# A change to a kernel

A Trainium2 kernel in raw Bass. Each change is traced through the code before it is run; then its result is given, and at the end why.

## The inputs

From the reference program:

~~~python
kernel_name = 'mk_decoder_postln_d1_seqx_r4_2d93b8'
~~~

The reference program's inputs, by name, type and shape:

~~~text
x: float32 [4, 1024, 256]
ctx_1024: float32 [4, 64, 256]
mask_1x1xSxS2_bk1: bool [1, 1, 1024, 64]
L0_attn_Wq: float32 [256, 256]
L0_attn_bq: float32 [256]
L0_attn_Wk: float32 [256, 256]
L0_attn_bk: float32 [256]
L0_attn_Wv: float32 [256, 256]
L0_attn_bv: float32 [256]
L0_attn_Wo: float32 [256, 256]
L0_attn_bo: float32 [256]
L0_xattn_w_q: float32 [256, 256]
L0_xattn_w_k: float32 [256, 256]
L0_xattn_w_v: float32 [256, 256]
L0_xattn_w_o: float32 [256, 256]
L0_ffn_w_gate: float32 [1024, 256]
L0_ffn_w_up: float32 [1024, 256]
L0_ffn_w_down: float32 [256, 1024]
~~~

## The kernel

This version passes the check below. Parts that the changes do not touch are left out, as marked.

~~~python
from contextlib import ExitStack
import concourse.bass as bass
from concourse import mybir
F32 = mybir.dt.float32
BF16 = mybir.dt.bfloat16
U8 = mybir.dt.uint8
ALU = mybir.AluOpType
ACT = mybir.ActivationFunctionType
AX = mybir.AxisListType
P = 128
BANK = 512
NBANK = 8
# ... lines 13 to 15 left out
ROUND = 1.5 * 2.0 ** 23
NEG = -1e30
OFF = -2.0 ** 100
Q_PART = [0, 0, 1, 1, 0, 2]
# ... lines 20 to 26 stand in the diff
           ("y2T", (1, 0)): 2, ("y2T", (1, 1)): 2, ("o2", 7): 0, ("xqT", (1, 1)): 1, ("down", 7): 2}
# ... lines 28 to 34 stand in the diff
class Signal:
    def __init__(self, sem, setup, per):
        self.sem, self.setup, self.per = sem, setup, per
    def at(self, b, n):
        return n if b is None else b * self.per + (self.setup + n)
class Unit:
    def __init__(self, kind, idx, taker, nbank=1, beside=False):
        self.kind, self.idx, self.taker, self.nbank, self.beside = kind, idx, taker, nbank, beside
        self.maxima, self.bank = [], None
class Plan:
    def __init__(self, units):
        pos, owner, self.count = 0, [None] * NBANK, {"act": 0, "dve": 0}
        self.beside = [u for u in units if u.beside]
        self.units, self.made = [u for u in units if not u.beside], 0
        self.find = {(u.kind, u.idx): u for u in units}
        for u in self.beside + self.units:
            self.made += 1
            u.ready = self.made
            u.free = {"act": 0, "dve": 0}
            if u.kind != "down" and not u.beside:
# ... lines 55 to 58 left out
            for k in range(u.bank, u.bank + u.nbank) if u.bank is not None else []:
                if owner[k] is not None:
# ... lines 61 to 64 left out
def decoder_layer(nc, x, ctx, mask, Wq, bq, Wk, bk, Wv, bv, Wo, bo, Xq, Xk, Xv, Xo, Wgate, Wup, Wdown, out):
    NB, T, C = x.shape
    TK = ctx.shape[1]
    H = 16
    D = C // H
    F = Wgate.shape[0]
    TB, CC, FC = T // P, C // P, F // P
    HG = 4
    NG = H // HG
    HC = P // D
    QC = T // BANK
    TH = BANK // P
    KR = len(Q_PART) * D
# ... lines 78 to 89 stand in the diff
    def ctx_units():
        return [Unit("k2", e, "dve") for e in range(CC)] + [Unit("v2", 0, "dve")]
    def prologue_units():
        units = projected(False) + [Unit("v", t, "dve") for t in range(TB)]
# ... lines 94 to 97 left out
    def batch_units(following):
        units = projected(True) if following else []
        for h in range(QC):
            units += [Unit("yT", (c, h), "act") for c in range(CC)]
            units += [Unit("o", t, "dve") for t in range(h * TH, (h + 1) * TH)]
        v_units = [Unit("v", t, "dve") for t in range(TB)] if following else []
# ... lines 104 to 109 left out
        for p, m in zip(range(H // 2), maxima(1)):
            units += [Unit("score2", (p, 0), "act"), m]
        units += [Unit("max2T", 1, "dve")]
        pv2 = [(g, h) for h in range(QC) for g in range(NG)]
        for n, (g, h) in enumerate(pv2):
# ... lines 115 to 122 left out
        units += [Unit("xqT", (c, 0), "act") for c in range(CC)]
        for t in range(TB + LAG_D):
            if t == TH:
                units += [Unit("xqT", (c, 1), "act") for c in range(CC)]
# ... lines 127 to 130 left out
            if following and t == TB - 2:
                units += [Unit("ctxT", 0, "act")]
            if following and t == TB:
# ... lines 134 to 137 left out
    prologue, whole, final = Plan(prologue_units()), Plan(batch_units(True)), Plan(batch_units(False))
    pv2_order = [u.idx for u in whole.units if u.kind == "pv2"]
    steps = []
    for g in range(NG):
        for c in range(QC):
            kbs = (c + 1) * BANK // P
            for kb in range(kbs):
                off = max(0, kb * P - c * BANK)
                steps.append((g, c, kb, off, kb * P >= c * BANK, kb == 0, kb == kbs - 1))
    NS = len(steps)
    SPG = NS // NG
    ends = [n for n, s in enumerate(steps) if s[6]]
    diag_count = [sum(s[4] for s in steps[:n + 1]) for n in range(NS)]
    max_units = []
    for qb in range(TB):
        w = (qb + 1) * P
        if w <= BANK:
            n = 1 if BANK // w == 3 else BANK // w
            max_units += [(qb, 0, w, list(range(h, min(h + n, HG))), True) for h in range(0, HG, n)]
        else:
            for h in range(HG):
                max_units += [(qb, 0, BANK, [h], False), (qb, BANK, w - BANK, [h], True)]
    NM = len(max_units)
    stream = [(g, i) for g in range(NG) for i in range(NM)]
    first_maxima, late = stream[:EARLY_MAXIMA], stream[EARLY_MAXIMA:]
    early = list(first_maxima)
    next_work = [[early.pop(0) for _ in range(PACE_NEXT.get(n, 0))] for n in range(NS + 3)]
    for u in whole.units:
# ... lines 166 to 172 left out
    assert SETUP_MAXIMA % SETUP_MAX_BANKS == 0
    max_work = []
    for g, c, kb, off, diag, first, last in steps:
        n = PACE_STEP[off] if len(max_work) >= PACE_FROM else 0
        max_work.append(late[:n])
        late = late[n:]
    EARLY = EARLY_MAXIMA // NM
# ... lines 180 to 186 stand in the diff
        for n in range(NS + 3):
            turn += [("max", m) for m in max_work[n]] if n < NS else []
            turn += [("early", m) for m in next_work[n] if plan.beside]
            turn += [("pre", u) for u in pre_work[n] if plan.beside] if n < NS else []
# ... lines 191 to 193 left out
        bank, before = {}, {}
        for n, (kind, what) in enumerate(turn):
# ... lines 196 to 200 left out
    def setup_bank(n):
        banks = NBANK - MAX_BANK if n < SETUP_MAXIMA else SETUP_MAX_BANKS
        return NBANK - banks + n % banks, max(0, n - banks + 1)
    bank_turns(whole)
# ... lines 205 to 211 stand in the diff
        wq, wk, wv, wo = (sb(f"w_{n}", [P, CC, C]) for n in "qkvo")
        xw = [sb(f"xw_{n}", [P, CC, C]) for n in "qkvo"]
        gateT, upT = sb("gateT", [P, CC, F], BF16), sb("upT", [P, CC, F], BF16)
        downT = sb("downT", [P, FC, C], BF16)
# ... lines 216 to 222 stand in the diff
        pick = sb("pick", [H, H, TK], BF16)
        headmask = sb("headmask", [P, HC])
        half = sb("half", [P, TH])
        round_c, unround_c = sb("round_c", [P, 1]), sb("unround_c", [P, 1])
        wsum, wmean, wscale = sb("wsum", [P, 3]), sb("wmean", [P, 3]), sb("wscale", [P, 3])
        wdq = sb("wdq", [P, 3])
        xt = sb("xt", [P, TB, C])
        y = sb("y", [P, TB, C])
        xT = sb("xT", [P, CC, T])
        ctx_t = sb("ctx_t", [P, C])
        ctxT = sb("ctxT", [P, CC, P])
        k2 = sb("k2", [P, CC, HC, TK])
        k2h = sb("k2h", [P, CC, HC, TK], BF16)
        v2 = sb("v2", [P, H // 2, 2, DV])
        q_stack, k_stack = sb("q_stack", [P, H, T], BF16), sb("k_stack", [P, H, T], BF16)
        v_aug = sb("v_aug", [P, TB, H, DV])
        probs = sb("probs", [P, 3, HG, BANK])
        o_sb = sb("o_sb", [P, 2, BANK])
# ... lines 241 to 244 left out
        shift2 = sb("shift2", [P, TB, H], BF16)
        shift2T = sb("shift2T", [P, T], BF16)
# ... lines 247 to 251 left out
        some_parts = sb("some_parts", [P, 2, 3, BANK], BF16)
        region = sb("region", [P, 2 * CC * T])
        CT = CC * T
        probs_f = probs[:].rearrange("p s h q -> p (s h q)")
        def view(at, n, dt=F32):
            v = probs_f[:, at:at + n]
            return v.bitcast(dt) if dt != F32 else v
        x_next = region[:, 0:CT].rearrange("p (t c) -> p t c", t=TB)
        full = region[:, CT:CT + 2 * BANK].rearrange("p (n q) -> p n q", n=2)
        rests = region[:, CT + 2 * BANK:CT + 4 * BANK].rearrange("p (n q) -> p n q", n=2)
        part_n = 3 * BANK // 2
        parts = [some_parts[:, n, :, :] for n in range(2)]
        parts += [region[:, n * part_n:(n + 1) * part_n].bitcast(BF16).rearrange("p (i q) -> p i q", i=3) for n in range(2)]
        turned = region[:, CT:2 * CT].rearrange("p (c t) -> p c t", c=CC)
# ... lines 266 to 272 stand in the diff
        xqT = view(5 * F, CT // 2, BF16).rearrange("p (c t) -> p c t", c=CC)
        raw = [xt[:].rearrange("p t c -> p (t c)"), view(0, CT), view(4 * F, CT)]
        xraw = [view(2 * F + n * CC * C, CC * C) for n in range(4)]
        mask_h = shift2T[:, 0:TB * TK]
        mask_raw = shift2T[:, TB * TK:TB * TK * 3 // 2].bitcast(U8)
        ps = st.enter_context(nc.psum_tensor("ps", [P, NBANK, BANK], F32))
# ... lines 279 to 282 left out
        def sem(name, setup=0, per=0):
            return Signal(st.enter_context(nc.semaphore(name)), setup, per)
        kq_loaded = sem("kq_loaded")
# ... lines 286 to 290 left out
        consts_ready = sem("consts_ready")
# ... lines 292 to 297 left out
        x_loaded = sem("x_loaded", 0, 16)
# ... lines 299 to 302 left out
        unit_ready = sem("unit_ready", prologue.made, whole.made)
        act_taken = sem("act_taken", prologue.count["act"], whole.count["act"])
        dve_taken = sem("dve_taken", prologue.count["dve"], whole.count["dve"])
        high_ready = sem("high_ready", 0, NP)
# ... lines 307 to 314 stand in the diff
        shift_turned = sem("shift_turned", 0, NG)
        shift_loaded = sem("shift_loaded", 0, 16 * HG * NG)
        scores_ready = sem("scores_ready", 0, 2 * NS)
        probs_ready = sem("probs_ready", 0, 2 * NS)
        probs_masked = sem("probs_masked", 0, diag_count[-1])
        mask_begun = st.enter_context(nc.semaphore("mask_begun"))
        pv_done = sem("pv_done", 0, NS)
        o_copied = sem("o_copied", 0, NG * QC)
        o_turned = sem("o_turned", 0, NG * QC)
        rden_ready = sem("rden_ready", 0, 2 * NG * QC)
        y_ready = sem("y_ready", 0, NG * QC)
        aggregate_begun = st.enter_context(nc.semaphore("aggregate_begun"))
        stats_made = sem("stats_made", 0, 3 * QC)
        stats_ready = sem("stats_ready", 0, 3 * QC)
        veps_ready = sem("veps_ready", 0, 3 * QC)
        rstd_ready = sem("rstd_ready", 0, 3 * QC)
        normed = sem("normed", 0, 3 * TB)
        dve_small = sem("dve_small", 0, 2 * QC + 2 * TB)
        x_scaled = sem("x_scaled", 0, QC)
        x_rounded = sem("x_rounded", 0, QC)
        dq_ready = sem("dq_ready", 0, QC)
        dq_d_ready = sem("dq_d_ready", 0, TB)
        hid_scaled = sem("hid_scaled", 0, TB)
        hid_rounded = sem("hid_rounded", 0, TB)
        stored = sem("stored", 16, 16)
# ... lines 340 to 372 stand in the diff
                sp.dma_start(dst.rearrange("p (c n) -> p c n", c=CC),
                             src.rearrange("(c p) n -> p c n", p=P)).then_inc(xw_loaded.sem, 16)
            for r in range(2):
                sp.dma_start(ctx_t[r * TK:(r + 1) * TK, :], ctx[0]).then_inc(ctx_loaded.sem, 16)
            sp.dma_start(mask_raw.rearrange("p (t k) -> p t k", k=TK),
                         mask[0, 0].rearrange("(t p) k -> p t k", p=P)).then_inc(xw_loaded.sem, 16)
            sp.dma_start(bo_b[:], bo.partition_broadcast(P)).then_inc(wo_loaded.sem, 16)
            sp.dma_start(wo[:], Wo.rearrange("(c p) n -> p c n", p=P)).then_inc(wo_loaded.sem, 16)
# ... lines 381 to 414 stand in the diff
        @block.gpsimd
        def _(pool):
            n_const = [0]
            def made(ins):
                n_const[0] += 1
                ins.then_inc(pool_ready.sem, 1)
                pool.wait_ge(pool_ready.sem, n_const[0])
            for t in (ident, ident_h):
                made(pool.memset(t[:], 0.0))
                made(pool.affine_select(out=t[:], in_=t[:], compare_op=ALU.not_equal, fill=1.0, base=0,
                                        pattern=[[-1, P]], channel_multiplier=1))
            made(pool.memset(round_c[:], ROUND))
            made(pool.memset(unround_c[:], -ROUND))
            made(pool.memset(ones[:], 1.0))
            made(pool.memset(causal[:], 0.0))
            made(pool.affine_select(out=causal[:], in_=causal[:], compare_op=ALU.is_ge, fill=NEG, base=0,
                                    pattern=[[-1, P]], channel_multiplier=1))
            made(pool.memset(off_id[:], 0.0))
            made(pool.affine_select(out=off_id[:], in_=off_id[:], compare_op=ALU.not_equal, fill=OFF, base=0,
                                    pattern=[[0, HC], [-1, TK]], channel_multiplier=1))
            made(pool.memset(pick[:], 0.0))
            made(pool.affine_select(out=pick[:], in_=pick[:], compare_op=ALU.not_equal, fill=1.0, base=0,
                                    pattern=[[-1, H], [0, TK]], channel_multiplier=1))
            made(pool.memset(headmask[:], 1.0))
            made(pool.affine_select(out=headmask[:], in_=headmask[:], compare_op=ALU.is_ge, fill=0.0, base=0,
                                    pattern=[[-D, HC]], channel_multiplier=1))
# ... lines 441 to 447 stand in the diff
            pool.memset(v2[TK:P, :, 1, D:DV], 1.0).then_inc(consts_ready.sem, 1)
            def batch(b):
                for n, (g, c, kb, off, diag, first, last) in enumerate(steps):
                    if diag:
# ... lines 452 to 460 left out
                            pool.wait_ge(res_loaded.sem, res_loaded.at(b, 16))
                        pool.tensor_tensor(xt[:, t, :], xt[:, t, :], bo_b[:], ALU.add).then_inc(biased.sem, 1)
                for i in range(3 * QC):
                    half_t = slice((i % QC) * TH, (i % QC + 1) * TH)
# ... lines 465 to 471 stand in the diff
        def _(pe):
            def turn(u, src, blocks=range(TH)):
                c, h = u.idx
                for i in blocks:
                    mm = pe.transpose(ps[:, u.bank, i * P:(i + 1) * P], src[:, h * TH + i, c * P:(c + 1) * P], ident[:])
                return mm
            def project(k, w, src, e, h, rows=range(CC)):
                for d in rows:
                    mm = pe.matmul(ps[:, k, :], w[:, d, e * P:(e + 1) * P],
                                   src[:, d, h * BANK:(h + 1) * BANK], start=(d == 0), stop=(d == CC - 1))
                return mm
            def project_tokens(u, w, src):
                for d in range(CC):
                    mm = pe.matmul(ps[:, u.bank, 0:C], src[:, d, u.idx * P:(u.idx + 1) * P], w[:, d, :],
                                   start=(d == 0), stop=(d == CC - 1))
                return mm
            def make(b, bt, plan, u, part=None):
                kind, k, find = u.kind, u.bank, plan.find
                rows = range(CC) if part is None else range(part * CC // 2, (part + 1) * CC // 2)
                blocks = range(TH) if part is None else range(part * TH // 2, (part + 1) * TH // 2)
# ... lines 492 to 495 left out
                if kind == "xT" and b is None:
# ... lines 497 to 499 left out
                    if part != 1:
                        pe.wait_ge(x_loaded.sem, x_loaded.at(b, 16))
                    mm = turn(u, x_next, blocks)
# ... lines 503 to 509 stand in the diff
                    else:
                        pe.wait_ge(act_taken.sem, act_taken.at(b, turned_x.taken))
                    mm = project(k, (wk, wq)[t], xT, e, h, rows)
                elif kind == "v":
                    if b is None and u.idx == 0:
                        pe.wait_ge(v_loaded.sem, 32)
                    mm = project_tokens(u, wv, xT)
                elif kind == "ctxT":
                    pe.wait_ge(ctx_loaded.sem, ctx_loaded.at(bt, 32))
                    for d in range(CC):
                        mm = pe.transpose(ps[:, k, d * P:(d + 1) * P], ctx_t[:, d * P:(d + 1) * P], ident[:])
                elif kind == "k2":
                    pe.wait_ge(act_taken.sem, act_taken.at(b, find["ctxT", 0].taken))
                    for d in range(CC):
                        mm = pe.matmul(ps[:, k, 0:TK], xw[1][:, d, u.idx * P:(u.idx + 1) * P], ctxT[:, d, 0:TK],
                                       start=(d == 0), stop=(d == CC - 1))
                elif kind == "v2":
                    for d in range(CC):
                        mm = pe.matmul(ps[:, k, 0:C], ctxT[:, d, :], xw[2][:, d, :],
                                       start=(d == 0), stop=(d == CC - 1))
                elif kind == "xwT":
                    pe.wait_ge(xw_loaded.sem, 80)
                    src = xraw[u.idx].rearrange("p (c n) -> p c n", c=CC)
                    for d in range(CC):
                        for e in range(CC):
                            at = d * C + e * P
                            mm = pe.transpose(ps[:, k, at:at + P], src[:, e, d * P:(d + 1) * P], ident[:])
# ... lines 537 to 541 left out
                elif kind == "wsum":
                    pe.wait_ge(wsum_ready.sem, 3)
                    mm = pe.matmul(ps[:, k, 0:3], ones[:], wsum[:], start=True, stop=True)
                elif kind == "wT":
                    n, d = u.idx
                    pe.wait_ge(tern_ready.sem, n + 1)
                    src = raw[n].rearrange("p (f d) -> p f d", f=FC)
                    for f in range(FC):
                        mm = pe.transpose(two_banks(k)[:, f * P:(f + 1) * P], src[:, f, d * P:(d + 1) * P], ident[:])
                elif kind == "wdT":
                    pe.wait_ge(tern_ready.sem, 3)
                    src = raw[2].rearrange("p (o f) -> p o f", o=CC)
                    for f in range(FC):
                        mm = pe.transpose(two_banks(k)[:, f * P:(f + 1) * P], src[:, u.idx, f * P:(f + 1) * P], ident[:])
                elif kind == "yT":
                    pe.wait_ge(y_ready.sem, y_ready.at(b, NG * QC))
                    mm = turn(u, y)
                elif kind == "o":
                    pe.wait_ge(act_taken.sem, act_taken.at(b, find["yT", (CC - 1, u.idx // TH)].taken))
# ... lines 561 to 564 left out
                elif kind == "q2":
                    pe.wait_ge(act_taken.sem, act_taken.at(b, find["x1T", (CC - 1, u.idx[1])].taken))
                    mm = project(k, xw[0], turned, *u.idx)
                elif kind == "max2":
                    t, e = u.idx
                    pe.wait_ge(act_taken.sem, act_taken.at(b, find["q2", (e, t // TH)].taken))
# ... lines 571 to 574 left out
                elif kind == "max2T":
                    h = u.idx
                    pe.wait_ge(dve_taken.sem, dve_taken.at(b, find["max2", ((h + 1) * TH - 1, CC - 1)].taken))
                    for i in range(TH):
                        mm = pe.transpose(bank_h(k)[0:H, i * P:(i + 1) * P], shift2[:, h * TH + i, :], ident_h[:])
                elif kind == "score2":
                    p, h = u.idx
                    pe.wait_ge(dve_taken.sem, dve_taken.at(b, find["max2T", h].taken))
                    e, i = 2 * p // HC, 2 * p % HC
                    q = slice(h * BANK, (h + 1) * BANK)
# ... lines 585 to 588 left out
                    mm = pe.matmul(ps[:, k, :], pick[:, 2 * p:2 * p + 2, :].rearrange("p h k -> p (h k)"),
                                   shift2T[0:H, q], start=False, stop=True)
                elif kind == "pv2":
                    g, h = u.idx
                    pe.wait_ge(act_taken.sem, act_taken.at(b, find["score2", (2 * g + 1, h)].taken))
# ... lines 594 to 597 left out
                elif kind == "turn2":
                    n = pv2_order.index(u.idx)
                    pe.wait_ge(act_taken.sem, act_taken.at(b, find["pv2", u.idx].taken))
                    for i in range(TH):
                        mm = pe.transpose(ps[:, k, i * P:(i + 1) * P], o_sb[:, n % 2, i * P:(i + 1) * P], ident[:])
                elif kind == "y2T":
                    pe.wait_ge(dve_taken.sem, dve_taken.at(b, find["turn2", (NG - 1, u.idx[1])].taken))
                    mm = turn(u, y)
                elif kind == "o2":
                    pe.wait_ge(act_taken.sem, act_taken.at(b, find["y2T", (CC - 1, u.idx // TH)].taken))
                    mm = project_tokens(u, xw[3], turned)
                elif kind == "xqT":
                    c, h = u.idx
                    pe.wait_ge(x_rounded.sem, x_rounded.at(b, h + 1))
                    mm = turn(u, xqr)
                elif kind in ("gate", "up"):
                    pe.wait_ge(act_taken.sem, act_taken.at(b, find["xqT", (CC - 1, u.idx // TH)].taken))
                    w = gateT if kind == "gate" else upT
                    for f in range(F // BANK):
                        for d in range(CC):
                            mm = pe.matmul(ps[:, k + f, :], xqT[:, d, u.idx * P:(u.idx + 1) * P],
                                           w[:, d, f * BANK:(f + 1) * BANK], start=(d == 0), stop=(d == CC - 1))
# ... lines 620 to 624 left out
                elif kind == "down":
                    side_free(b, plan, u)
                    pe.wait_ge(act_taken.sem, act_taken.at(b, find["hT", u.idx].taken))
                    for f in range(FC):
                        mm = pe.matmul(ps[:, k, 0:C], hT[:, u.idx % 2, f, :], downT[:, f, :],
                                       start=(f == 0), stop=(f == FC - 1))
                if part != 0:
                    mm.then_inc(unit_ready.sem, 1)
# ... lines 633 to 637 left out
                    pe.wait_ge(max_taken.sem, max_taken.at(bm, g * NM + i + 1))
                if kind in ("pre", "down"):
                    pe.wait_ge(dve_taken.sem, dve_taken.at(b, before.taken))
            def max_unit(b, bt, plan, g, i):
# ... lines 642 to 649 stand in the diff
                        pe.wait_ge(max_taken.sem, max_taken.at(bt, EARLY_MAXIMA))
                    bank = plan.side_bank[g, i]
                else:
                    bank, taken = setup_bank(n)
                    if taken:
                        pe.wait_ge(max_taken.sem, taken)
                for j, hl in enumerate(heads):
                    h = g * HG + hl
                    mm = pe.matmul(ps[:, bank, j * w:(j + 1) * w], q_stack[0:KR, h, qb * P:(qb + 1) * P],
                                   k_stack[0:KR, h, k0:k0 + w], start=True, stop=not diag)
# ... lines 660 to 663 left out
            def scores(b, n, pair):
# ... lines 665 to 668 left out
                for i in range(2):
                    h = g * HG + 2 * pair + i
                    mm = pe.matmul(ps[:, 2 * pair + i, 0:BANK - off], k_stack[0:SH + 1, h, kb * P:(kb + 1) * P],
                                   q_stack[0:SH + 1, h, c * BANK + off:(c + 1) * BANK], start=True, stop=True)
                mm.then_inc(scores_ready.sem, 1)
            def outputs(b, n):
# ... lines 675 to 678 left out
                if first and g > 0:
                    pe.wait_ge(y_ready.sem, y_ready.at(b, (g - 1) * QC + c + 1))
                for i in range(HG):
                    mm = pe.matmul(ps[DV * i:DV * (i + 1), 4 + c, off:BANK], v_aug[:, kb, g * HG + i, :],
                                   probs[:, n % 3, i, 0:BANK - off], start=first, stop=last)
                mm.then_inc(pv_done.sem, 1)
            def attention(b, plan):
                pe.wait_ge(act_taken.sem, act_taken.at(b, 0))
                pe.wait_ge(dve_taken.sem, dve_taken.at(b, 0))
                for n in range(NS + 3):
                    work = list(max_work[n]) if n < NS else []
# ... lines 690 to 693 left out
                    if n < NS:
                        if n % SPG == 0:
                            g = n // SPG
# ... lines 697 to 699 left out
                        halved = plan.beside and not max_work[n] and not next_work[n]
# ... lines 701 to 706 left out
                    if 1 <= n <= NS:
                        outputs(b, n - 1)
                    some(NM)
                    if plan.beside:
# ... lines 711 to 719 left out
                    if plan.beside and n < NS:
# ... lines 721 to 727 left out
            for u in prologue.units:
                if u.kind == "xwT" and u.idx == 0:
                    pe.wait_ge(consts_ready.sem, 1)
                make(None, 0, prologue, u)
                for g, i in u.maxima:
                    max_unit(None, 0, prologue, g, i)
            pe.wait_ge(act_taken.sem, prologue.count["act"])
            pe.wait_ge(dve_taken.sem, prologue.count["dve"])
            for g, i in setup_rest:
# ... lines 737 to 743 stand in the diff
                    for g, i in u.maxima:
                        max_unit(b, b + 1, whole, g, i)
            attention(NB - 1, final)
            for u in final.units:
                make(NB - 1, None, final, u)
        @block.scalar
        def _(act):
            def take(b, bt, plan, u):
                act.wait_ge(unit_ready.sem, unit_ready.at(b, u.ready))
                kind, k, find = u.kind, u.bank, plan.find
                if kind == "xT":
                    c, h = u.idx
                    ins = act.activation(xT[:, c, h * BANK:(h + 1) * BANK], ps[:, k, :], ACT.Copy)
                elif kind in ("yT", "x1T", "y2T"):
                    c, h = u.idx
                    ins = act.activation(turned[:, c, h * BANK:(h + 1) * BANK], ps[:, k, :], ACT.Copy)
                elif kind == "ctxT":
                    ins = act.activation(ctxT[:].rearrange("p d k -> p (d k)"), ps[:, k, 0:CC * P], ACT.Copy)
                elif kind == "xwT":
                    ins = act.activation(xw[u.idx][:].rearrange("p d e -> p (d e)"), ps[:, k, :], ACT.Copy)
# ... lines 764 to 768 left out
                elif kind == "wdT":
                    ins = act.activation(downT[:, :, u.idx * P:(u.idx + 1) * P],
                                         two_banks(k).rearrange("p (f o) -> p f o", f=FC), ACT.Identity,
                                         bias=unround_c[:, 0:1])
# ... lines 773 to 779 stand in the diff
                elif kind == "score2":
                    p, h = u.idx
                    if h > 0:
                        act.wait_ge(unit_ready.sem, unit_ready.at(b, find["pv2", (p // 2, h - 1)].ready))
                    ins = act.activation(p2[:, p, :], ps[:, k, :], ACT.Exp)
                elif kind == "pv2":
                    n = pv2_order.index(u.idx)
                    if n >= 2:
                        act.wait_ge(unit_ready.sem, unit_ready.at(b, find["turn2", pv2_order[n - 2]].ready))
                    ins = act.activation(o_sb[:, n % 2, :], ps[:, k, :], ACT.Copy)
                elif kind == "xqT":
                    c, h = u.idx
                    ins = act.activation(xqT[:, c, h * BANK:(h + 1) * BANK], ps[:, k, :], ACT.Identity, bias=unround_c[:, 0:1])
                elif kind == "gate":
                    if u.idx >= 2:
                        act.wait_ge(dve_taken.sem, dve_taken.at(b, find["up", u.idx - 2].taken))
# ... lines 796 to 799 left out
                elif kind == "hT":
                    if u.idx >= 2:
                        act.wait_ge(unit_ready.sem, unit_ready.at(b, find["down", u.idx - 2].ready))
# ... lines 803 to 809 left out
            def round_tokens(b, h):
                act.wait_ge(x_scaled.sem, x_scaled.at(b, h + 1))
                for t in range(h * TH, (h + 1) * TH):
                    ins = act.activation(xqr[:, t, :], xt[:, t, :], ACT.Identity, bias=round_c[:, 0:1], scale=qs[:, t:t + 1])
                ins.then_inc(x_rounded.sem, 1)
            def units(b, bt, plan):
                for u in plan.units:
# ... lines 817 to 823 stand in the diff
                            act.wait_ge(rest_ready.sem, m + 1)
                            act.activation(parts[m % SLOTS][:, 1, :], rests[:, m % 2, :], ACT.Copy).then_inc(mid_ready.sem, 1)
                    if u.kind == "wsum":
                        act.wait_ge(ffn_loaded.sem, 48)
# ... lines 828 to 835 left out
                    if (u.kind, u.idx) == ("xqT", (0, 0)):
# ... lines 837 to 839 left out
                    if u.taker == "act":
                        take(b, bt, plan, u)
# ... lines 842 to 845 left out
            def attention(b):
                for n in range(NS + 2):
                    if n < NS:
                        g, c, kb, off, diag, first, last = steps[n]
                        for pair in range(2):
                            act.wait_ge(scores_ready.sem, scores_ready.at(b, 2 * n + pair + 1))
                            if n >= 3 and pair == 0:
                                act.wait_ge(pv_done.sem, pv_done.at(b, n - 2))
                            act.activation(probs[:, n % 3, 2 * pair:2 * pair + 2, 0:BANK - off],
                                           ps[:, 2 * pair:2 * pair + 2, 0:BANK - off], ACT.Exp
                                           ).then_inc(probs_ready.sem, 1)
                    if n - 2 in ends:
                        m = ends.index(n - 2)
                        act.wait_ge(pv_done.sem, pv_done.at(b, n - 1))
                        if m >= 2:
                            act.wait_ge(o_turned.sem, o_turned.at(b, m - 1))
# ... lines 862 to 868 stand in the diff
            units(NB - 1, None, final)
        @block.vector
# ... lines 871 to 877 stand in the diff
                if n >= 2:
                    dve.wait_ge(low_ready.sem, low_ready.at(bt, n - 1))
                dve.wait_ge(high_ready.sem, high_ready.at(bt, n + 1))
                dve.tensor_tensor(rests[:, n % 2, :], full[:, n % 2, :], parts[n % SLOTS][:, 0, :], ALU.subtract
                                  ).then_inc(rest_ready.sem, 1)
            def middle(bt, n):
                dve.wait_ge(rest_ready.sem, rest_ready.at(bt, n + 1))
                dve.tensor_copy(parts[n % SLOTS][:, 1, :], rests[:, n % 2, :]).then_inc(mid_ready.sem, 1)
            def low(bt, n):
                dve.wait_ge(mid_ready.sem, mid_ready.at(bt, n + 1))
                dve.tensor_tensor(parts[n % SLOTS][:, 2, :], rests[:, n % 2, :], parts[n % SLOTS][:, 1, :], ALU.subtract
                                  ).then_inc(low_ready.sem, 1)
            def prepare(b, bt, plan, u):
                take(b, bt, plan, u)
                if u.kind == "kq":
                    n = u.idx
                    if n >= 1:
                        rest(bt, n - 1)
                    high(b, bt, plan, n)
                    if n >= 1:
                        middle(bt, n - 1)
                        low(bt, n - 1)
                    if n == NP - 1:
                        rest(bt, n)
                        middle(bt, n)
                        low(bt, n)
            def prepare_first(u):
# ... lines 905 to 910 left out
                if n == NP - 1:
# ... lines 912 to 914 left out
            def normalise(b, m, src, g, c, ready):
                o = src.rearrange("p (n d) -> p n d", d=DV)
                dve.reciprocal(rden[:, m % 2, :], o[:, :, D]).then_inc(rden_ready.sem, 1)
                dve.wait_ge(rden_ready.sem, rden_ready.at(b, m + 1))
                dve.tensor_tensor(
                    y[:, c * TH:(c + 1) * TH, g * HG * D:(g + 1) * HG * D].rearrange("p i (h d) -> p i h d", d=D),
                    o[:, :, 0:D].rearrange("p (i h) d -> p i h d", h=HG),
                    rden[:, m % 2, :].rearrange("p (i h) -> p i h", h=HG).unsqueeze(3).broadcast_to([P, TH, HG, D]),
                    ALU.mult).then_inc(ready.sem, 1)
            def take(b, bt, plan, u):
                dve.wait_ge(unit_ready.sem, unit_ready.at(b, u.ready))
                kind, k, find = u.kind, u.bank, plan.find
                if kind == "xT":
                    c, h = u.idx
                    ins = dve.tensor_copy(xT[:, c, h * BANK:(h + 1) * BANK], ps[:, k, :])
                elif kind == "kq":
                    n = u.idx
                    t, e, h = pieces[n]
                    if b is None and n == 0:
                        dve.wait_ge(bias_scaled.sem, 1)
                    if n >= 2:
                        dve.wait_ge(rest_ready.sem, rest_ready.at(bt, n - 1))
                    bias, scale = ((bk_c, 1.0), (bqs_c, SCALE))[t]
                    ins = dve.tensor_scalar(full[:, n % 2, :], ps[:, k, :], scale, bias[:, e:e + 1], ALU.mult, ALU.add)
                elif kind == "v":
                    ins = dve.tensor_tensor(v_aug[:, u.idx, :, 0:D], ps[:, k, 0:C].rearrange("p (h d) -> p h d", d=D),
                                            bv_b[:].rearrange("p (h d) -> p h d", d=D), ALU.add)
                elif kind == "k2":
                    for dst in (k2h, k2):
                        ins = dve.tensor_tensor(dst[:, u.idx, :, :], ps[:, k, 0:TK].unsqueeze(1).broadcast_to([P, HC, TK]),
                                                headmask[:].unsqueeze(2).broadcast_to([P, HC, TK]), ALU.mult)
                elif kind == "v2":
                    src = ps[:, k, 0:C].rearrange("p (n i d) -> p n i d", i=2, d=D)
# ... lines 948 to 951 left out
                elif kind in ("o", "o2"):
                    if kind == "o" and u.idx == 0:
                        dve.wait_ge(biased.sem, biased.at(b, TB))
                    ins = dve.tensor_tensor(xt[:, u.idx, :], ps[:, k, 0:C], xt[:, u.idx, :], ALU.add)
# ... lines 956 to 965 left out
                elif kind == "up":
                    t = u.idx
                    dve.wait_ge(act_taken.sem, act_taken.at(b, find["gate", t].taken))
                    if t >= len(hid):
                        dve.wait_ge(unit_ready.sem, unit_ready.at(b, find["hT", t - len(hid)].ready))
                    ins = dve.scalar_tensor_tensor(hid[t % len(hid)], two_banks(k),
                                                   dq_u[:, t:t + 1], gated[:, t % 2, :], ALU.mult, ALU.mult)
                elif kind == "down":
                    t = u.idx
                    dve.wait_ge(dq_d_ready.sem, dq_d_ready.at(b, t + 1))
                    ins = dve.scalar_tensor_tensor(xt[:, t, :], ps[:, k, 0:C], dq_d[:, t:t + 1], xt[:, t, :],
                                                   ALU.mult, ALU.add)
                ins.then_inc(dve_taken.sem, 1)
            def norm_stats(b, i, h, summed):
# ... lines 980 to 983 left out
                dve.wait_ge(stats_made.sem, stats_made.at(b, i * QC + h + 1))
# ... lines 985 to 988 left out
                dve.wait_ge(stats_ready.sem, stats_ready.at(b, i * QC + h + 1))
                dve.tensor_scalar(veps[:, h * TH:(h + 1) * TH], mv[:, h * TH:(h + 1) * TH, 1], EPS, None, ALU.add
                                  ).then_inc(veps_ready.sem, 1)
            def norm_apply(b, i, h):
                dve.wait_ge(rstd_ready.sem, rstd_ready.at(b, i * QC + h + 1))
# ... lines 994 to 1011 left out
            def hidden_quantum(b, plan, t):
                dve.wait_ge(dve_taken.sem, dve_taken.at(b, plan.find["up", t].taken))
# ... lines 1014 to 1038 left out
            def attention(b, plan):
                for n in range(NS + 3):
                    for g, i in max_work[n] if n < NS else []:
                        take_max(b, plan, g, i)
                    if plan.beside:
# ... lines 1044 to 1050 left out
                    if plan.beside and n < NS:
                        for u in pre_work[n]:
                            prepare(b, b + 1, plan, u)
            def units(b, bt, plan):
                small[0] = 0
                for u in plan.units:
                    at = (u.kind, u.idx)
                    if u.kind == "v" and b is None and u.idx == 0:
# ... lines 1059 to 1067 left out
                    elif u.taker == "dve":
                        take(b, bt, plan, u)
# ... lines 1070 to 1097 left out
                    for g, i in u.maxima:
                        take_max(bt, plan, g, i)
            def weight_means(u):
                dve.wait_ge(dve_taken.sem, u.taken)
                dve.tensor_scalar(wdq[:], wmean[:], 1.0 / QMAX, None, ALU.mult)
                dve.reciprocal(wscale[:], wmean[:]).then_inc(wscale_ready.sem, 1)
            def ternary(n):
# ... lines 1105 to 1116 stand in the diff
            attention(NB - 1, final)
            units(NB - 1, None, final)
            norm_apply(NB - 1, 2, 1)
_INS = ["x", "ctx_1024", "mask_1x1xSxS2_bk1", "L0_attn_Wq", "L0_attn_bq", "L0_attn_Wk", "L0_attn_bk", "L0_attn_Wv",
        "L0_attn_bv", "L0_attn_Wo", "L0_attn_bo", "L0_xattn_w_q", "L0_xattn_w_k", "L0_xattn_w_v", "L0_xattn_w_o",
        "L0_ffn_w_gate", "L0_ffn_w_up", "L0_ffn_w_down"]
def kernel(**inputs):
# ... lines 1124 to 1128 left out
    for name in _INS:
        a = np.ascontiguousarray(inputs[name])
        arrays[f"in_{name}"] = a
        args.append(nc.dram_tensor(f"in_{name}", a.shape, mybir.dt.from_np(a.dtype), kind="ExternalInput").ap())
    shape = inputs["x"].shape
    args.append(nc.dram_tensor("out_x", shape, F32, kind="ExternalOutput").ap())
# ... lines 1135 to 1137 left out
~~~

## The check

Each version is built for the chip and then run in the instruction-level simulator with its race detector on. The run must end, and the outputs must be finite and agree with the reference within bounds. A version can fail by a data race, a semaphore race, a deadlock, NaN or inf, wrong values, a read of memory that it has not written, or a refusal by the build. The simulator fills memory that was never written with NaN and refuses most reads of bytes that still belong to an earlier tile.

## Change 1, to the kernel above

~~~diff
--- before.py
+++ after.py
@@ -20,7 +20,8 @@
 K_PART = [0, 1, 0, 1, 2, 0]
 MAX_BANK = 6
 EARLY_MAXIMA = 82
-PACE_NEXT = {42: 1, 44: 1, 46: 1, 47: 1, 48: 2, 49: 2, 50: 2}
+PACE_NEXT = {n: 1 for n in range(34, 48)}
+PACE_NEXT.update({48: 2, 49: 2, 50: 2})
 PACE = {"o": 1, "v": 1, "pv2": 1, "turn2": 1, "o2": 1, "score2": 2}
 PACE_AT = {("yT", (1, 0)): 3, ("yT", (1, 1)): 2, ("o", 3): 0, ("o", 4): 0, ("o", 7): 0, ("v", 0): 0,
            ("x1T", (1, 0)): 2, ("x1T", (1, 1)): 2, ("score2", (4, 1)): 0, ("score2", (7, 1)): 0,
@@ -28,7 +29,7 @@
 PACE_FROM = 0
 PACE_STEP = {0: 4, 128: 3, 256: 2, 384: 2}
 V_AT = [1, 3]
-PRE_AT = [16, 17, 20, 22, 23, 28, 29, 29, 34, 39, 41, 43]
+PRE_AT = [4, 5, 8, 10, 11, 16, 17, 22, 28, 31, 34, 38]
 PACE_SETUP = {"maskT": 12, "wsum": 8, "wT": 2, "wdT": 2}
 SETUP_MAX_BANKS = 4
 BIAS_AT = 16
@@ -78,12 +79,14 @@
     SH = KR
     DV = 32
     SCALE = float(D) ** -0.5
+    MOVED = 16 * len(Q_PART)
     WCOUNT = 1.0 / (F * C)
     SLOTS = 4
     assert P % D == 0 and T % BANK == 0 and 2 * TK == P and SH % 32 == 0 and C == 2 * P
     pieces = [(t, e, h) for e in range(CC) for t in range(2) for h in range(QC)]
     NP = len(pieces)
     assert NP == CC * SLOTS
+    LAST_MOVES = sorted(range(NP // CC, NP), key=lambda n: -pieces[n][0])
     def projected(beside):
         return ([Unit("xT", (c, h), "dve" if beside else "act", beside=beside) for h in range(QC) for c in range(CC)]
                 + [Unit("kq", n, "dve", beside=beside) for n in range(NP)])
@@ -180,7 +183,6 @@
     assert not early and not late
     for g in range(EARLY, NG):
         assert (g, NM - 1) in sum(max_work[:g * SPG], [])
-    assert PRE_AT[len(whole.beside) // 2 - 1] > SPG * NG // CC
     pre_work = [[whole.beside[m] for m, at in enumerate(PRE_AT) if at == n] for n in range(NS)]
     def bank_turns(plan):
         turn = []
@@ -205,7 +207,6 @@
     bank_turns(final)
     x_v = x.rearrange("b (t p) c -> b p t c", p=P)
     out_v = out.rearrange("b (t p) c -> b p t c", p=P)
-    scratch = nc.dram_tensor("parts_dram", [2, 3, C, T], BF16).ap()
     with ExitStack() as st:
         def sb(name, shape, dt=F32):
             return st.enter_context(nc.sbuf_tensor(name, shape, dt))
@@ -216,7 +217,7 @@
         bq_c, bk_c, bqs_c = sb("bq_c", [P, CC]), sb("bk_c", [P, CC]), sb("bqs_c", [P, CC])
         bv_b, bo_b = sb("bv_b", [P, C]), sb("bo_b", [P, C])
         ident, ident_h = sb("ident", [P, P]), sb("ident_h", [P, P], BF16)
-        ones = sb("ones", [P, P])
+        ones, ones_h = sb("ones", [P, P]), sb("ones_h", [P, P], BF16)
         causal = sb("causal", [P, P], BF16)
         maskT = sb("maskT", [TK, T], BF16)
         off_id = sb("off_id", [TK, HC, TK], BF16)
@@ -266,7 +267,7 @@
         q2T = region[:, 0:CT].rearrange("p (c t) -> p c t", c=CC)
         q2h = view(4 * F, CT // 2, BF16).rearrange("p (c t) -> p c t", c=CC)
         p2 = probs[:, 0:2, :, :].rearrange("p s h q -> p (s h) q")
-        xqr = q_stack[:, H // 2:H, :].rearrange("p h t -> p (h t)")[:, 0:2 * CT].bitcast(F32).rearrange("p (t c) -> p t c", t=TB)
+        xqr = y[:]
         gated = region[:, 0:2 * F].rearrange("p (n f) -> p n f", n=2)
         hid = [region[:, CT + n * F:CT + (n + 1) * F] for n in range(2)] + [view(2 * F, F)]
         hT = view(3 * F, F, BF16).rearrange("p (n f t) -> p n f t", n=2, f=FC)
@@ -307,8 +308,9 @@
         rest_ready = sem("rest_ready", 0, NP)
         mid_ready = sem("mid_ready", 0, NP)
         low_ready = sem("low_ready", 0, NP)
-        part_stored = [sem(f"part_stored{n}", 0, 16 * NP // SLOTS) for n in range(SLOTS)]
-        stack_loaded = [sem(f"stack_loaded{e}", 0, 16 * 2 * len(Q_PART)) for e in range(CC)]
+        part_moved = [sem(f"part_moved{n}", 0, MOVED * NP // SLOTS) for n in range(SLOTS)]
+        ones_moved = sem("ones_moved")
+        columns_ready = sem("columns_ready")
         max_scores = sem("max_scores", 0, NM * NG)
         max_taken = sem("max_taken", 0, NM * NG)
         shift_ready = sem("shift_ready", 0, NG)
@@ -340,33 +342,25 @@
         block = st.enter_context(nc.Block())
         @block.sync
         def _(sp):
-            def store_parts(bt, e):
-                for n, (t, e_n, h) in enumerate(pieces):
-                    if e_n == e:
-                        sp.wait_ge(low_ready.sem, low_ready.at(bt, n + 1))
-                        sp.dma_start(scratch[t, :, e * P:(e + 1) * P, h * BANK:(h + 1) * BANK].rearrange("i p q -> p i q"),
-                                     parts[n % SLOTS]).then_inc(part_stored[n % SLOTS].sem, 16)
-            def load_stacks(b, bt, e):
-                for m in range(SLOTS):
-                    sp.wait_ge(part_stored[m].sem, part_stored[m].at(bt, 16 * (e + 1)))
-                for t, (stack, order) in enumerate(((k_stack, K_PART), (q_stack, Q_PART))):
-                    if b is not None and t == 1 and e == CC - 1:
-                        sp.wait_ge(unit_ready.sem, unit_ready.at(b, whole.find["xqT", (CC - 1, QC - 1)].ready))
-                    for j, i in enumerate(order):
-                        sp.dma_start(stack[j * D:(j + 1) * D, e * HC:(e + 1) * HC, :],
-                                     scratch[t, i, e * P:(e + 1) * P, :].rearrange("(h d) n -> d h n", d=D)
-                                     ).then_inc(stack_loaded[e].sem, 16)
+            def move_part(bt, n):
+                t, e, h = pieces[n]
+                stack, order = ((k_stack, K_PART), (q_stack, Q_PART))[t]
+                sp.wait_ge(low_ready.sem, low_ready.at(bt, n + 1))
+                for j, i in enumerate(order):
+                    sp.dma_start(stack[j * D:(j + 1) * D, e * HC:(e + 1) * HC, h * BANK:(h + 1) * BANK],
+                                 parts[n % SLOTS][:, i, :]).then_inc(part_moved[n % SLOTS].sem, 16)
             def load_shift(bt, g):
                 sp.wait_ge(shift_turned.sem, shift_turned.at(bt, g + 1))
                 row = q_stack[SH:SH + 1, g * HG:(g + 1) * HG, :].rearrange("o h (t i q) -> o i (h t) q", i=HG, q=P // HG)
                 for i in range(HG):
                     sp.dma_start(row[:, i], shiftT[i * 32:(i + 1) * 32, :]).then_inc(shift_loaded.sem, 16)
             sp.dma_start(y[:], x_v[0]).then_inc(first_loaded.sem, 16)
-            for dst, src in ((wk, Wk), (wq, Wq)):
+            for dst, src in ((xw[1], Wk), (xw[0], Wq)):
                 sp.dma_start(dst[:], src.rearrange("(c p) n -> p c n", p=P)).then_inc(kq_loaded.sem, 16)
             for dst, src in ((bq_c, bq), (bk_c, bk)):
-                sp.dma_start(dst[:], src.rearrange("(c p) -> p c", p=P),
-                             allow_slow_non_contiguous=True).then_inc(kq_loaded.sem, 16)
+                for c in range(CC):
+                    sp.dma_start(dst[:, c:c + 1], src[c * P:(c + 1) * P].rearrange("(h d) -> d h", d=D),
+                                 allow_slow_non_contiguous=True).then_inc(kq_loaded.sem, 16)
             sp.dma_start(wv[:], Wv.rearrange("(c p) n -> p c n", p=P)).then_inc(v_loaded.sem, 16)
             sp.dma_start(bv_b[:], bv.partition_broadcast(P)).then_inc(v_loaded.sem, 16)
             for dst, src in zip(xraw, (Xq, Xk, Xv, Xo)):
@@ -381,34 +375,40 @@
             for dst, src in zip(raw, (Wgate, Wup, Wdown)):
                 sp.dma_start(dst.rearrange("p (c n) -> p c n", n=src.shape[1]),
                              src.rearrange("(c p) n -> p c n", p=P)).then_inc(ffn_loaded.sem, 16)
-            for e in range(CC):
-                store_parts(0, e)
-                load_stacks(None, 0, e)
+            sp.wait_ge(consts_ready.sem, 1)
+            sp.dma_start(k_stack[SH:SH + 1, :, :].rearrange("o h t -> o (h t)"), ones_h[:]).then_inc(ones_moved.sem, 16)
+            for n in range(NP):
+                move_part(0, n)
             for g in range(EARLY):
                 load_shift(0, g)
             sp.wait_ge(unit_ready.sem, prologue.find["wT", (0, CC - 1)].ready)
             sp.sem_inc(stored.sem, stored.setup)
             def batch(b, plan, following):
                 if following:
+                    for sig in part_moved[2:]:
+                        sp.wait_ge(sig.sem, sig.at(b, sig.per))
                     sp.dma_start(x_next, x_v[b + 1]).then_inc(x_loaded.sem, 16)
                 sp.wait_ge(stored.sem, stored.at(b, 0))
                 sp.dma_start(xt[:], x_v[b]).then_inc(res_loaded.sem, 16)
-                for g in range(EARLY, NG):
+                for g in range(EARLY, NG - 1):
                     load_shift(b, g)
                 if following:
-                    for e in range(CC):
-                        store_parts(b + 1, e)
-                        if e == 0:
-                            load_stacks(b, b + 1, e)
+                    sp.wait_ge(scores_ready.sem, scores_ready.at(b, 2 * SPG * NG // CC))
+                    for n in range(NP // CC):
+                        move_part(b + 1, n)
+                load_shift(b, NG - 1)
+                if following:
+                    sp.wait_ge(scores_ready.sem, scores_ready.at(b, 2 * NS))
+                    for n in LAST_MOVES:
+                        move_part(b + 1, n)
                     sp.wait_ge(unit_ready.sem, unit_ready.at(b, plan.find["yT", (0, 0)].ready))
                     for r in range(2):
                         sp.dma_start(ctx_t[r * TK:(r + 1) * TK, :], ctx[b + 1]).then_inc(ctx_loaded.sem, 16)
-                    load_stacks(b, b + 1, CC - 1)
                     for g in range(EARLY):
                         load_shift(b + 1, g)
                 sp.wait_ge(normed.sem, normed.at(b, 3 * TB))
                 sp.dma_start(out_v[b], xt[:]).then_inc(stored.sem, 16)
-            with sp.Fori(0, NB - 1) as b:
+            for b in range(NB - 1):
                 batch(b, whole, True)
             batch(NB - 1, final, False)
             sp.wait_ge(stored.sem, (NB + 1) * stored.per)
@@ -441,7 +441,7 @@
             made(pool.affine_select(out=headmask[:], in_=headmask[:], compare_op=ALU.is_ge, fill=0.0, base=D - 1,
                                     pattern=[[D, HC]], channel_multiplier=-1))
             made(pool.memset(half[:], -0.5))
-            made(pool.memset(k_stack[SH:SH + 1, :, :], 1.0))
+            made(pool.memset(ones_h[:], 1.0))
             made(pool.memset(shift[:], -NEG))
             made(pool.memset(v2[:], 0.0))
             made(pool.memset(v2[0:TK, :, 0, D:DV], 1.0))
@@ -465,7 +465,7 @@
                     pool.wait_ge(veps_ready.sem, veps_ready.at(b, i + 1))
                     pool.tensor_tensor(rstd[:, half_t], veps[:, half_t], half[:], ALU.pow).then_inc(rstd_ready.sem, 1)
             pool.wait_ge(wo_loaded.sem, 32)
-            with pool.Fori(0, NB - 1) as b:
+            for b in range(NB - 1):
                 batch(b)
             batch(NB - 1)
         @block.tensor
@@ -503,7 +503,7 @@
                 elif kind == "kq":
                     t, e, h = pieces[u.idx]
                     if b is None and u.idx == 0:
-                        pe.wait_ge(kq_loaded.sem, 64)
+                        pe.wait_ge(columns_ready.sem, 2)
                     turned_x = find["xT", (CC - 1, h)]
                     if turned_x.taker == "dve":
                         pe.wait_ge(dve_taken.sem, dve_taken.at(b, turned_x.taken))
@@ -642,8 +642,8 @@
                 qb, k0, w, heads, diag = max_units[i]
                 n = g * NM + i
                 if i == 0 and g % (NG // CC) == 0:
-                    e = g * CC // NG
-                    pe.wait_ge(stack_loaded[e].sem, stack_loaded[e].at(bt, stack_loaded[e].per))
+                    for sig in part_moved:
+                        pe.wait_ge(sig.sem, sig.at(bt, MOVED * (g * CC // NG + 1)))
                 if plan is not prologue:
                     side_free(b, plan, (g, i))
                     if (g, i) == stream[EARLY_MAXIMA]:
@@ -737,7 +737,8 @@
                 max_unit(None, 0, prologue, g, i)
             pe.wait_ge(max_taken.sem, EARLY_MAXIMA)
             pe.wait_ge(wo_loaded.sem, 32)
-            with pe.Fori(0, NB - 1) as b:
+            pe.wait_ge(ones_moved.sem, 16)
+            for b in range(NB - 1):
                 attention(b, whole)
                 for u in whole.units:
                     make(b, b + 1, whole, u)
@@ -773,7 +774,7 @@
                 elif kind == "q2":
                     e, h = u.idx
                     if bt is not None and u.idx == (0, 0):
-                        for sig in part_stored:
+                        for sig in part_moved[2:]:
                             act.wait_ge(sig.sem, sig.at(bt, sig.per))
                     for dst in (q2h, q2T):
                         ins = act.activation(dst[:, e, h * BANK:(h + 1) * BANK], ps[:, k, :], ACT.Copy, scale=SCALE)
@@ -817,7 +818,7 @@
                     if u.kind == "kq":
                         n = u.idx
                         if n >= SLOTS:
-                            act.wait_ge(part_stored[n % SLOTS].sem, 16 * (n // SLOTS))
+                            act.wait_ge(part_moved[n % SLOTS].sem, MOVED * (n // SLOTS))
                         act.wait_ge(dve_taken.sem, u.taken)
                         act.activation(parts[n % SLOTS][:, 0, :], full[:, n % 2, :], ACT.Copy).then_inc(high_ready.sem, 1)
                         for m in range(max(0, n - 1), n if n < NP - 1 else NP):
@@ -862,7 +863,7 @@
                         act.activation(o_sb[:, m % 2, :], ps[:, 4 + steps[n - 2][1], :], ACT.Copy
                                        ).then_inc(o_copied.sem, 1)
             units(None, 0, prologue)
-            with act.Fori(0, NB - 1) as b:
+            for b in range(NB - 1):
                 attention(b)
                 units(b, b + 1, whole)
             attention(NB - 1)
@@ -871,7 +872,7 @@
         def _(dve):
             def high(b, bt, plan, n):
                 if n >= SLOTS:
-                    dve.wait_ge(part_stored[n % SLOTS].sem, part_stored[n % SLOTS].at(bt, 16 * (n // SLOTS)))
+                    dve.wait_ge(part_moved[n % SLOTS].sem, part_moved[n % SLOTS].at(bt, MOVED * (n // SLOTS)))
                 dve.wait_ge(dve_taken.sem, dve_taken.at(b, plan.find["kq", n].taken))
                 dve.tensor_copy(parts[n % SLOTS][:, 0, :], full[:, n % 2, :]).then_inc(high_ready.sem, 1)
             def rest(bt, n):
@@ -1105,12 +1106,15 @@
                 dve.wait_ge(tern_rounded.sem, n + 1)
                 dve.tensor_scalar(raw[n], raw[n], ROUND - 1.0, ROUND + 1.0, ALU.max, ALU.min).then_inc(tern_ready.sem, 1)
             dve.memset(v_aug[:, :, :, D:DV], 1.0)
-            dve.wait_ge(kq_loaded.sem, 64)
+            dve.wait_ge(kq_loaded.sem, 96)
+            for dst, src in ((wk, xw[1]), (wq, xw[0])):
+                dve.tensor_copy(dst[:].rearrange("p c (e d h) -> p (c e) d h", e=CC, d=D),
+                                src[:].rearrange("p c (e h d) -> p (c e) d h", e=CC, d=D)).then_inc(columns_ready.sem, 1)
             dve.tensor_scalar(bqs_c[:], bq_c[:], SCALE, None, ALU.mult).then_inc(bias_scaled.sem, 1)
             units(None, 0, prologue)
             for g, i in setup_rest:
                 take_max(0, prologue, g, i)
-            with dve.Fori(0, NB - 1) as b:
+            for b in range(NB - 1):
                 attention(b, whole)
                 units(b, b + 1, whole)
                 norm_apply(b, 2, 1)
~~~

### Trace

1. Hunks in order.
- PACE_NEXT gains steps 34..47. PRE_AT becomes 4..38.
- MOVED=96 and LAST_MOVES are added. The PRE_AT assert and the DRAM scratch go.
- `ones_h` is added. `xqr` becomes `y[:]`.
- `part_stored` and `stack_loaded` become `part_moved[4]`. `ones_moved` and `columns_ready` are added.
- SP moves parts straight into the stacks. Wk/Wq land in xw[1]/xw[0], and biases are loaded permuted.
- SP's batch order changes. Pool writes ones_h. PE, ACT and DVE waits are changed to match. DVE copies permute wk/wq. Every printed `Fori` over batches becomes a Python loop.

2. Sizes: k_stack rows of 16 give D=16, C=256, T=1024, HC=8, QC=2, NG=4, KR=SH=96. Steps per group are 4+8=12, so NS=48. Pieces are 0,1=(k,e0), 2,3=(q,e0), 4,5=(k,e1), 6,7=(q,e1). The stable sort gives LAST_MOVES=[6,7,4,5].

3. Does the permutation agree? DVE writes wk as `(e d h)` from `(e h d)`, so projected partition p is d*8+head. Each move streams source partition p into destination `[16, 8, 512]`, whose flat order is also d, head, q. The bias source `(h d) -> d h` streams d*8+h into 128 partitions. All three use one order, and values agree.

4. Are these DMAs legal? Counts are 128*512=16*8*512, 128=16*8, and 128*128=16*1024. Both sides keep partitions in dim 0, as the Trainium skill requires on its DMA page; later steps stay inside a partition row. `load_shift` already streams 32 source partitions into one partition's `[1, 32, 32]` row, so unequal shapes of equal count are in use. Whether the builder accepts 128 against 16x8 is not printed; it is a residual risk. DVE's copy has a partition dim plus `[4,16,8]` on both sides, within SBUF.

5. Loading counts: kq_loaded receives two weights and four bias DMAs, 6*16=96, matching `dve.wait_ge(kq_loaded.sem, 96)`. PE waits columns_ready 2, from two copies. xw[0] and xw[1] are later overwritten by ACT's xwT. The list starts with `projected(False)`, so PE's kq wait precedes xwT, and ACT follows unit_ready. The copy is ordered before the overwrite.

6. The removed k_stack memset: Pool's `made(pool.memset(ones_h...))` completes before the consts_ready memset. SP waits consts_ready, then PE waits ones_moved 16 before the first attention. Only scores read row 96; maxima use `0:KR`. Is the row ever overwritten? Moves touch rows 0..95, so no.

7. Slot counting: six DMAs per piece give 96, two pieces per slot give 192=per. `high(n>=4)` waits at(bt,96), so piece n-4 has fully left the slot before piece n exists. Can piece 4's increments meet a 96 wait early? No: piece 4 needs low_ready 5, behind high(4), behind the full 96. PE waits 96 for g=0 and 192 for g=2, in all four slots.

8. high(0..3) have no `part_moved` wait. Could they overwrite the previous pieces 4..7 in flight? NM=1+2+4+4+32=43. (2,0) is stream index 86, late index 4. Step 0 takes four, so it lies in step 1. PE there waits 192 per slot, before kq0 at step 11. DVE reaches high(0) only after unit_ready from later PE work. The earlier PRE_AT is still behind that wait.

9. When may e=0 stacks be overwritten? SP waits scores_ready at 2*12*4//2=48, all scores of groups 0 and 1. Late maxima of group 1 end at late index 3, in step 0. PE matmuls complete in program order, as the Trainium skill says, so heads 0..7 have no reader left. Pieces 4..7 wait for 96 scores; group 3's maxima end at late index 89, at step 28.

10. Deadlock around SP's new order? It loads shifts 1 and 2, moves 0..3, then shift 3. Group 2's maxima end at late index 46, step 14. Piece 3 needs low(3), done in prepare(kq4) at step 28. There `high(4)` needs piece 0 moved, which needs scores through step 23 and low(0). Both are earlier. Then low(3) runs, SP moves piece 3 and loads shift 3, before group 3's scores at step 36. PE's first early maximum at step 34 needs piece 3 too: step 28 suffices. kq7 at step 38 needs only piece 3. Nothing inside attention needs LAST_MOVES.

11. Does moving 6,7 before 4,5 starve anything? low(7) follows prepare(kq7) and waits for no later move. All four arrive without cycles.

12. Region: parts[2] and [3] occupy floats 0..1535, under x_next 0..2047. SP's batch(b) waits `part_moved[2:]` at(b, per) first, covering pieces 6 and 7. The previous FFN's gated data is finished by the `normed` wait (for b>0). ACT's q2T write waits part_moved[2:] at(bt, per). `turned` starts at 2048 and misses the parts.

13. xqr=y: do halves collide? Rounding h writes tokens 4h..4h+3; y2T(h) reads the same tokens, ends before o2 and the norm that leads to x_scaled. Half 1 of y2T reads only tokens 4..7. Next batch's normalise comes after PE's xqT. Shape [P,TB,C] and fp32 match. q_stack's upper heads no longer hold xqr, so dropping the wait on xqT is covered.

14. Pacing: PRE_AT still has 12 entries for 4+8 units. PACE_NEXT now gives 14+6=20 against 10. Unit capacity is 63+16=79; needed is 62 against 72. The existing surplus, 79 over 72, and 152 over 90 for late, imply truncation rather than strict popping in at least the printed `late[:n]`. Lines 166-172 are left out. Steps 34 and 38 now carry both an early maximum and a pre unit; the bank turn lists early then pre. The matching PE and DVE lines are left out in part; DVE's printed pre loop does come after its omitted early part.

15. Python loops: `Signal.at` yields the same values with integers, and the final batch already used integers. `ones_h` adds 256 bytes per partition; the full space sum cannot be formed.

16. Weighing: no printed line leaves a race or cycle. The riskiest access is the direct move into k_stack heads 0..7 during attention, closed by `scores_ready.at(b, 2 * SPG * NG // CC)`. Remaining doubt is the builder's treatment of unequal DMA shapes and the hidden bank lines. The forecast is a pass.

Verdict before the run: it passes the check (chance of passing: 77 in 100).

### Result

The version passed the check. It also gave the right result on a Trainium2 chip.

## Why change 1 passed

A near version failed with a data race:

~~~text
RaceCondition: Single-core race (core 0)
WRITE(region) without proper synchronization with prior op READ(region) that updates part_moved2 to 176, but this WRITE only waited on part_moved2 >= 96. Both are SDMA packets (numbered per (queue, engine) ring, over the whole run, in the order their producers registered them): prior is packets on HWDGE queue of SP (qSPDynamicHW) engines 0,1,2,3,4,5,6,7,8,9,10,11,12,13,14,15 (#62 on engine 0); current is packets on HWDGE queue of SP (qSPDynamicHW) engines 0,1,2,3,4,5,6,7,8,9,10,11,12,13,14,15 (#74 on engine 0): the two DMAs spray these bytes over their engines differently (or the simulator doe [cut]
[cut]
~~~

From that version to this one:

~~~diff
--- before.py
+++ after.py
@@ -386,4 +386,6 @@
             def batch(b, plan, following):
                 if following:
+                    for sig in part_moved[2:]:
+                        sp.wait_ge(sig.sem, sig.at(b, sig.per))
                     sp.dma_start(x_next, x_v[b + 1]).then_inc(x_loaded.sem, 16)
                 sp.wait_ge(stored.sem, stored.at(b, 0))
~~~

The easiest place to break is the `x_next` load. `parts[2]` and `parts[3]` lie in floats 0 to 1535 of `region`, and `x_next` covers floats 0 to 2047. The stack moves now read these parts directly as SP DMAs, six per piece.

The near version lacks `sp.wait_ge(sig.sem, sig.at(b, sig.per))` over `part_moved[2:]`. Its message names a WRITE of `region` against a READ that brings `part_moved2` to 176, with only 96 waited for. Piece 2 ends at 96 and piece 6 at 192, so 176 is the fifth move of piece 6. The writer is the first `sp.dma_start(x_next, x_v[b + 1])`, the only DMA line of SP that writes `region`. The 96 it had came with the `low_ready` wait for piece 6, behind the wait of 96 on its slot; `load_shift(0, 0)`, whose maxima wait `MOVED*(g * CC // NG + 1)` = 96, carries the same.

Both DMAs are issued by SP, but the Trainium skill's DMA page says that the same queue does not order them and that the completion semaphore must be waited for. With `per` = 96*8//4 = 192, slots 2 and 3 are both drained before the load.

The other new reuse is closed as well: `scores_ready.at(b, 2 * SPG * NG // CC)` is 48 at b = 0, covering all scores of groups 0 and 1 before heads 0 to 7 are overwritten. The late maxima of group 1 come earlier in PE order.

The trace in hindsight. Step 12 decided it: it placed the parts under `x_next` and cited the 192 wait that the near version lacks. Recounted and holding: 48 steps, 43 maxima per group, late index 46 at step 14 and 89 at step 28, moves [6,7,4,5], capacity 79 against 62 needed. Step 16 called the `k_stack` move the riskiest access; the near run shows the `x_next` load as a place that did break. The pass settles the doubt of step 4: the builder takes 128 partitions against `[16, 8, 512]`, and the chip result was right. Step 14 rested partly on left-out lines for unit pacing and bank turns; the pass shows that they hold for this version.

To carry over. When a staging buffer comes to be read directly by DMAs, find every later writer of the same bytes, DMA loads on the same queue included, and, unless it is a DMA on the same queue that sprays these bytes over the engines in the same way, check that it waits, itself or through another engine's wait that it comes behind, for a full completion count that covers the last reader, not that of an earlier piece.
